# Decoder layer: rotary tables rebuilt per head group on GpSimd, replacing the one table shared by all heads

A Trainium2 kernel in Tile, reviewed for correctness before it was run.

## The reference

~~~python
import numpy as np
import jax
import jax.numpy as jnp
def _softmax(x, axis=-1):
    return jax.nn.softmax(x, axis=axis)
def _gelu(x):
    return jax.nn.gelu(x, approximate=True)
def _silu(x):
    return jax.nn.silu(x)
def _sigmoid(x):
    return jax.nn.sigmoid(x)
def _layernorm(x, axis=-1, eps=1e-05):
    m = jnp.mean(x, axis=axis, keepdims=True)
    v = jnp.var(x, axis=axis, keepdims=True)
    return (x - m) / jnp.sqrt(v + eps)
def _scatter_add(tgt, idx, src, axis=0):
    return tgt.at[idx].add(src)
def _segment_sum(src, seg, n):
    return jax.ops.segment_sum(src, seg, n)
kernel_name = 'mk_decoder_preln_d1_seqx_r4_10c95d'
def setup_inputs(seed: int=0):
    np.random.seed(seed)
    _w = jnp.asarray
    def _rec_inputs():
        import jax
        import jax.numpy as jnp
        _rk = jax.random.key(seed)
        x = 0.0001212 + 1 * jax.random.normal(jax.random.fold_in(_rk, 1), (16, 128, 512), jnp.float32)
        _lenS = 128 - jax.random.randint(jax.random.fold_in(_rk, 7), (16,), 0, max(1, 128 // 4) + 1, jnp.int32)
        _lenS2 = 128 - jax.random.randint(jax.random.fold_in(_rk, 8), (16,), 0, max(1, 128 // 4) + 1, jnp.int32)
        _ctx_2048P = jax.random.normal(jax.random.fold_in(_rk, 11), (16, 16, 512), jnp.float32)
        _ctx_2048c = jax.random.dirichlet(jax.random.fold_in(_rk, 511), 0.3 * jnp.ones((16,), jnp.float32), (16, 128))
        _ctx_2048t = jnp.einsum('bsk,bkd->bsd', _ctx_2048c, _ctx_2048P)
        _ctx_2048t = _ctx_2048t * jax.lax.rsqrt(jnp.mean(jnp.square(_ctx_2048t)) + 1e-12) * 0.953939
        ctx_2048 = 0.000173663 + 1.0001 * (_ctx_2048t + 0.3 * jax.random.normal(jax.random.fold_in(_rk, 611), (16, 128, 512), jnp.float32))
        return (x, ctx_2048)
    x, ctx_2048 = _rec_inputs()
    def _L0_attn_setup():
        import jax, jax.numpy as jnp
        import numpy as np
        B, T, D_MODEL = (2, 512, 512)
        N_HEADS, D_HEAD = (16, 128)
        MAX_SEQ_LEN = 512
        LOGIT_SOFTCAP = 50.0
        EPS = 1e-06
        def precompute_rope(dim, max_seq_len, theta=10000.0):
            freqs = 1.0 / theta ** (np.arange(0, dim, 2, dtype=np.float32) / dim)
            t = np.arange(max_seq_len, dtype=np.float32)
            angles = np.outer(t, freqs)
            return (jnp.asarray(np.cos(angles)), jnp.asarray(np.sin(angles)))
        def rmsnorm(x, w):
            return x * jax.lax.rsqrt(jnp.mean(x * x, axis=-1, keepdims=True) + EPS) * w
        def apply_rope(x, cos, sin):
            n = x.shape[1]
            x1, x2 = (x[..., ::2], x[..., 1::2])
            c = cos[:n][None, :, None, :]
            s = sin[:n][None, :, None, :]
            out = jnp.stack([x1 * c - x2 * s, x1 * s + x2 * c], axis=-1)
            return out.reshape(x.shape)
        key = jax.random.key(seed)
        ks = jax.random.split(key, 6)
        x = jax.random.normal(ks[0], (B, T, D_MODEL), dtype=jnp.float32)
        wq = 0.02 * jax.random.normal(ks[1], (N_HEADS * D_HEAD, D_MODEL), dtype=jnp.float32)
        wk = 0.02 * jax.random.normal(ks[2], (N_HEADS * D_HEAD, D_MODEL), dtype=jnp.float32)
        wv = 0.02 * jax.random.normal(ks[3], (N_HEADS * D_HEAD, D_MODEL), dtype=jnp.float32)
        wo = 0.02 * jax.random.normal(ks[4], (D_MODEL, N_HEADS * D_HEAD), dtype=jnp.float32)
        q_norm_w = jnp.ones((D_HEAD,), dtype=jnp.float32)
        k_norm_w = jnp.ones((D_HEAD,), dtype=jnp.float32)
        rope_cos, rope_sin = precompute_rope(D_HEAD, MAX_SEQ_LEN)
        return {'x': x, 'wq': wq, 'wk': wk, 'wv': wv, 'wo': wo, 'q_norm_w': q_norm_w, 'k_norm_w': k_norm_w, 'rope_cos': rope_cos, 'rope_sin': rope_sin}
    _L0_attn_all = _L0_attn_setup()
    _L0_attn_in = {k: v for k, v in _L0_attn_all.items() if k in ('wq', 'wk', 'wv', 'wo', 'q_norm_w', 'k_norm_w', 'rope_cos', 'rope_sin')}
    del _L0_attn_all
    def _L0_xattn_setup():
        import jax, jax.numpy as jnp
        import numpy as np
        B_DIM, T_DIM, C_DIM = (16, 256, 512)
        def _wkv(w, u, k, v):
            Bn, Tn, Cn = k.shape
            NEG_INF = jnp.float32(-1e+38)
            def step(carry, kv_t):
                p, q, o = carry
                kt, vt = kv_t
                no = jnp.maximum(o, u + kt)
                A = jnp.exp(o - no)
                E = jnp.exp(u + kt - no)
                y = (A * p + E * vt) / (A * q + E)
                no2 = jnp.maximum(w + o, kt)
                A2 = jnp.exp(w + o - no2)
                E2 = jnp.exp(kt - no2)
                return ((A2 * p + E2 * vt, A2 * q + E2, no2), y)
            init = (jnp.zeros((Bn, Cn), k.dtype), jnp.zeros((Bn, Cn), k.dtype), jnp.full((Bn, Cn), NEG_INF, k.dtype))
            kT = jnp.moveaxis(k, 1, 0)
            vT = jnp.moveaxis(v, 1, 0)
            _, yT = jax.lax.scan(step, init, (kT, vT))
            return jnp.moveaxis(yT, 0, 1)
        key = jax.random.key(seed)
        k1, k2, k3, k4 = jax.random.split(key, 4)
        w = -jnp.exp(jax.random.normal(k1, (C_DIM,), jnp.float32))
        u = jax.random.normal(k2, (C_DIM,), jnp.float32)
        k = jax.random.normal(k3, (B_DIM, T_DIM, C_DIM), jnp.float32)
        v = jax.random.normal(k4, (B_DIM, T_DIM, C_DIM), jnp.float32)
        return {'B': B_DIM, 'T': T_DIM, 'C': C_DIM, 'w': w, 'u': u, 'k': k, 'v': v}
    _L0_xattn_all = _L0_xattn_setup()
    _L0_xattn_in = {k: v for k, v in _L0_xattn_all.items() if k in ('w', 'u')}
    del _L0_xattn_all
    def _L0_ffn_setup():
        import jax, jax.numpy as jnp
        import numpy as np
        H, I, E, TOP_K = (512, 352, 16, 6)
        IS = 704
        NORM_TOPK_PROB = False
        def _silu_and_mul(gate_up):
            d = gate_up.shape[-1] // 2
            g, u = (gate_up[..., :d], gate_up[..., d:])
            return jax.nn.silu(g) * u
        key = jax.random.key(seed)
        ks = jax.random.split(key, 6)
        s = 0.02
        return {'x': jax.random.normal(ks[0], (1, 512, H), jnp.float32), 'gate_w': jax.random.normal(ks[1], (E, H), jnp.float32) * s, 'w1': jax.random.normal(ks[2], (E, 2 * I, H), jnp.float32) * s, 'w2': jax.random.normal(ks[3], (E, H, I), jnp.float32) * s, 'shared_w1': jax.random.normal(ks[4], (2 * IS, H), jnp.float32) * s, 'shared_w2': jax.random.normal(ks[5], (H, IS), jnp.float32) * s}
    _L0_ffn_all = _L0_ffn_setup()
    _L0_ffn_in = {k: v for k, v in _L0_ffn_all.items() if k in ('gate_w', 'w1', 'w2', 'shared_w1', 'shared_w2')}
    del _L0_ffn_all
    return {'x': x, 'ctx_2048': ctx_2048, 'L0_attn_wq': _L0_attn_in['wq'], 'L0_attn_wk': _L0_attn_in['wk'], 'L0_attn_wv': _L0_attn_in['wv'], 'L0_attn_wo': _L0_attn_in['wo'], 'L0_attn_q_norm_w': _L0_attn_in['q_norm_w'], 'L0_attn_k_norm_w': _L0_attn_in['k_norm_w'], 'L0_attn_rope_cos': _L0_attn_in['rope_cos'], 'L0_attn_rope_sin': _L0_attn_in['rope_sin'], 'L0_xattn_w': _L0_xattn_in['w'], 'L0_xattn_u': _L0_xattn_in['u'], 'L0_ffn_gate_w': _L0_ffn_in['gate_w'], 'L0_ffn_w1': _L0_ffn_in['w1'], 'L0_ffn_w2': _L0_ffn_in['w2'], 'L0_ffn_shared_w1': _L0_ffn_in['shared_w1'], 'L0_ffn_shared_w2': _L0_ffn_in['shared_w2']}
def reference(x, ctx_2048, L0_attn_wq, L0_attn_wk, L0_attn_wv, L0_attn_wo, L0_attn_q_norm_w, L0_attn_k_norm_w, L0_attn_rope_cos, L0_attn_rope_sin, L0_xattn_w, L0_xattn_u, L0_ffn_gate_w, L0_ffn_w1, L0_ffn_w2, L0_ffn_shared_w1, L0_ffn_shared_w2):
    import jax
    import jax.numpy as jnp
    def _L0_attn_ref(x, wq, wk, wv, wo, q_norm_w, k_norm_w, rope_cos, rope_sin):
        import jax, jax.numpy as jnp
        import numpy as np
        B, T, D_MODEL = (2, 512, 512)
        N_HEADS, D_HEAD = (16, 128)
        MAX_SEQ_LEN = 512
        LOGIT_SOFTCAP = 50.0
        EPS = 1e-06
        def precompute_rope(dim, max_seq_len, theta=10000.0):
            freqs = 1.0 / theta ** (np.arange(0, dim, 2, dtype=np.float32) / dim)
            t = np.arange(max_seq_len, dtype=np.float32)
            angles = np.outer(t, freqs)
            return (jnp.asarray(np.cos(angles)), jnp.asarray(np.sin(angles)))
        def rmsnorm(x, w):
            return x * jax.lax.rsqrt(jnp.mean(x * x, axis=-1, keepdims=True) + EPS) * w
        def apply_rope(x, cos, sin):
            n = x.shape[1]
            x1, x2 = (x[..., ::2], x[..., 1::2])
            c = cos[:n][None, :, None, :]
            s = sin[:n][None, :, None, :]
            out = jnp.stack([x1 * c - x2 * s, x1 * s + x2 * c], axis=-1)
            return out.reshape(x.shape)
        Bx, Tx, _ = x.shape
        scale = D_HEAD ** (-0.5)
        q = (x @ wq.T).reshape(Bx, Tx, N_HEADS, D_HEAD).transpose(0, 2, 1, 3)
        k = (x @ wk.T).reshape(Bx, Tx, N_HEADS, D_HEAD).transpose(0, 2, 1, 3)
        v = (x @ wv.T).reshape(Bx, Tx, N_HEADS, D_HEAD).transpose(0, 2, 1, 3)
        q = rmsnorm(q, q_norm_w)
        k = rmsnorm(k, k_norm_w)
        q = apply_rope(q, rope_cos, rope_sin)
        k = apply_rope(k, rope_cos, rope_sin)
        scores = jnp.einsum('bhtd,bhsd->bhts', q, k) * scale
        scores = LOGIT_SOFTCAP * jnp.tanh(scores / LOGIT_SOFTCAP)
        mask = jnp.triu(jnp.ones((Tx, Tx), dtype=bool), k=1)
        scores = jnp.where(mask[None, None], -jnp.inf, scores)
        attn = jax.nn.softmax(scores, axis=-1)
        out = jnp.einsum('bhts,bhsd->bhtd', attn, v)
        out = out.transpose(0, 2, 1, 3).reshape(Bx, Tx, N_HEADS * D_HEAD)
        return out @ wo.T
    def _L0_xattn_ref(B, T, C, w, u, k, v):
        import jax, jax.numpy as jnp
        import numpy as np
        B_DIM, T_DIM, C_DIM = (16, 256, 512)
        def _wkv(w, u, k, v):
            Bn, Tn, Cn = k.shape
            NEG_INF = jnp.float32(-1e+38)
            def step(carry, kv_t):
                p, q, o = carry
                kt, vt = kv_t
                no = jnp.maximum(o, u + kt)
                A = jnp.exp(o - no)
                E = jnp.exp(u + kt - no)
                y = (A * p + E * vt) / (A * q + E)
                no2 = jnp.maximum(w + o, kt)
                A2 = jnp.exp(w + o - no2)
                E2 = jnp.exp(kt - no2)
                return ((A2 * p + E2 * vt, A2 * q + E2, no2), y)
            init = (jnp.zeros((Bn, Cn), k.dtype), jnp.zeros((Bn, Cn), k.dtype), jnp.full((Bn, Cn), NEG_INF, k.dtype))
            kT = jnp.moveaxis(k, 1, 0)
            vT = jnp.moveaxis(v, 1, 0)
            _, yT = jax.lax.scan(step, init, (kT, vT))
            return jnp.moveaxis(yT, 0, 1)
        return _wkv(w, u, k, v)
    def _L0_ffn_ref(x, gate_w, w1, w2, shared_w1, shared_w2):
        import jax, jax.numpy as jnp
        import numpy as np
        H, I, E, TOP_K = (512, 352, 16, 6)
        IS = 704
        NORM_TOPK_PROB = False
        def _silu_and_mul(gate_up):
            d = gate_up.shape[-1] // 2
            g, u = (gate_up[..., :d], gate_up[..., d:])
            return jax.nn.silu(g) * u
        B, S, Hd = x.shape
        xf = x.reshape(-1, Hd)
        T = xf.shape[0]
        shared_out = _silu_and_mul(xf @ shared_w1.T) @ shared_w2.T
        logits = xf @ gate_w.T
        probs = jax.nn.softmax(logits.astype(jnp.float32), axis=-1)
        routing_weights, selected = jax.lax.top_k(probs, TOP_K)
        if NORM_TOPK_PROB:
            routing_weights = routing_weights / routing_weights.sum(-1, keepdims=True)
        combine = jnp.zeros((T, E), jnp.float32).at[jnp.arange(T)[:, None], selected].add(routing_weights).astype(x.dtype)
        gate_up = jnp.einsum('th,eoh->teo', xf, w1)
        act = _silu_and_mul(gate_up)
        moe_out = jnp.einsum('te,tei,ehi->th', combine, act, w2)
        return (moe_out + shared_out).reshape(B, S, Hd)
    x = x + _L0_attn_ref(_layernorm(x, axis=-1), L0_attn_wq, L0_attn_wk, L0_attn_wv, L0_attn_wo, L0_attn_q_norm_w, L0_attn_k_norm_w, L0_attn_rope_cos, L0_attn_rope_sin)
    x = x + _L0_xattn_ref(16, 128, 512, L0_xattn_w, L0_xattn_u, _layernorm(x, axis=-1), ctx_2048)
    x = x + _L0_ffn_ref(_layernorm(x, axis=-1), L0_ffn_gate_w, L0_ffn_w1, L0_ffn_w2, L0_ffn_shared_w1, L0_ffn_shared_w2)
    return x
_drawn_inputs = setup_inputs
def setup_inputs(seed=0):
    import zlib
    import numpy as np
    out = dict(_drawn_inputs(seed))
    spreads = {'L0_attn_q_norm_w': (1.0, 0.6), 'L0_attn_k_norm_w': (1.0, 0.6)}
    factors = {'L0_ffn_gate_w': 8.0,
     'L0_ffn_w1': 7.157,
     'L0_ffn_w2': 7.185,
     'L0_ffn_shared_w1': 8.0,
     'L0_ffn_shared_w2': 8.0}
    for name, (base, spread) in spreads.items():
        noise = np.random.default_rng([zlib.crc32(name.encode()), seed]).standard_normal(out[name].shape)
        drawn = base * np.exp(spread * noise) if base else spread * noise
        out[name] = jnp.asarray(drawn.astype(out[name].dtype))
    for name, factor in factors.items():
        out[name] = (out[name] * factor).astype(out[name].dtype)
    return out
~~~

## The kernel before

This version gave wrong values:

~~~text
output 0 (16, 128, 512): relative error 1.702e-01 (under 2e-2 is asked for); farthest at (2, 35, 409): -54.67155456542969 for -99.24657440185547
~~~

~~~python
from contextlib import ExitStack
import concourse.bass as bass
import concourse.tile as tile
from concourse import mybir
from concourse.masks import make_identity
from concourse._compat import with_exitstack
F32 = mybir.dt.float32
I32 = mybir.dt.int32
AF = mybir.ActivationFunctionType
ALU = mybir.AluOpType
AX = mybir.AxisListType
PSUM = bass.MemoryType.PSUM
P = 128
B, T, D = 16, 128, 512
NC = D // P
HEADS, DH = 16, 128
HG = 4
NG = HEADS // HG
NE, TOPK = 16, 6
I = 352
NS = 2
IBLK = ((0, 128), (128, 128), (256, 96))
NB = 4
BPB = B // NB
CAP = 50.0
NEG = -1e38
@with_exitstack
def decoder_layer(
    ctx: ExitStack,
    tc: tile.TileContext,
    x: bass.AP,
    vt: bass.AP,
    wqkv: bass.AP,
    wo: bass.AP,
    normw: bass.AP,
    rcos: bass.AP,
    rsin: bass.AP,
    wdec: bass.AP,
    ubon: bass.AP,
    gatew: bass.AP,
    w1: bass.AP,
    w2: bass.AP,
    out: bass.AP,
):
    nc = tc.nc
    const = ctx.enter_context(tc.tile_pool(name="const", bufs=1))
    resid = ctx.enter_context(tc.tile_pool(name="resid", bufs=1))
    small = ctx.enter_context(tc.tile_pool(name="small", bufs=4))
    lnp = ctx.enter_context(tc.tile_pool(name="lnp", bufs=2))
    ident = const.tile([P, P], F32, name="ident")
    make_identity(nc, ident)
    xr = []
    for b in range(B):
        t = resid.tile([P, D], F32, tag=f"x{b}", name=f"x{b}")
        xr.append(t)
    nc.sync.dma_start(out=xr[0], in_=x[0])
    def rsqrt(v, n, tag):
        half = small.tile([P, n], I32, tag=f"{tag}_half", name=f"{tag}_half")
        nc.vector.tensor_scalar(half, v.bitcast(I32), 1, None, op0=ALU.logical_shift_right)
        guess = small.tile([P, n], I32, tag=f"{tag}_guess", name=f"{tag}_guess")
        nc.vector.tensor_scalar(
            guess, half, -1.0, float(0x5F3759DF), op0=ALU.mult, op1=ALU.add
        )
        y = guess.bitcast(F32)
        h = small.tile([P, n], F32, tag=f"{tag}_h", name=f"{tag}_h")
        nc.vector.tensor_scalar(h, v, -0.5, None, op0=ALU.mult)
        for _ in range(3):
            t = small.tile([P, n], F32, tag=f"{tag}_t", name=f"{tag}_t")
            nc.vector.tensor_tensor(t, h, y, ALU.mult)
            nc.vector.tensor_tensor(t, t, y, ALU.mult)
            y2 = small.tile([P, n], F32, tag=f"{tag}_y", name=f"{tag}_y")
            nc.vector.scalar_tensor_tensor(y2, t, 1.5, y, op0=ALU.add, op1=ALU.mult)
            y = y2
        return y
    def layernorm(src):
        st = small.tile([P, 6], F32, tag="ln_st", name="ln_st")
        nc.vector.bn_stats(st, src)
        mv = small.tile([P, 2], F32, tag="ln_mv", name="ln_mv")
        nc.vector.bn_aggr(mv, st)
        v = small.tile([P, 1], F32, tag="ln_v", name="ln_v")
        nc.vector.tensor_scalar(v, mv[:, 1:2], 1e-5, None, op0=ALU.add)
        r = rsqrt(v, 1, "ln")
        xn = lnp.tile([P, D], F32, tag="xn", name="xn")
        nc.vector.tensor_scalar(
            xn, src, mv[:, 0:1], r, op0=ALU.subtract, op1=ALU.mult
        )
        return xn
    def transpose4(ps, src):
        for c in range(4):
            nc.tensor.transpose(ps[:, c, :], src[:, c, :], ident)
    with ExitStack() as att:
        acon = att.enter_context(tc.tile_pool(name="acon", bufs=1))
        wp = att.enter_context(tc.tile_pool(name="wp", bufs=2))
        wk2 = att.enter_context(tc.tile_pool(name="wk2", bufs=2))
        wk1 = att.enter_context(tc.tile_pool(name="wk1", bufs=1))
        ps2 = att.enter_context(tc.tile_pool(name="ps2", bufs=2, space=PSUM))
        ps1 = att.enter_context(tc.tile_pool(name="ps1", bufs=4, space=PSUM))
        def load_group(g):
            wt = wp.tile([P, NC, 3, HG * DH], F32, tag="wqkv", name=f"wqkv{g}")
            for c in range(NC):
                nc.sync.dma_start(out=wt[:, c], in_=wqkv[g, :, c])
            ot = wp.tile([P, HG, D], F32, tag="wo", name=f"wo{g}")
            nc.sync.dma_start(out=ot, in_=wo[g])
            return wt, ot
        wb = acon.tile([P, 2, DH], F32, name="wb")
        nc.sync.dma_start(out=wb, in_=normw.partition_broadcast(P))
        cs = acon.tile([P, 2, DH // 2], F32, name="cs")
        nc.sync.dma_start(out=cs[:, 0], in_=rcos[0:T])
        nc.sync.dma_start(out=cs[:, 1], in_=rsin[0:T])
        weights = {0: load_group(0)}
        for b in range(1, B):
            nc.sync.dma_start(out=xr[b], in_=x[b])
        tc_ = acon.tile([P, 2, DH], F32, name="tc_")
        ts_ = acon.tile([P, 2, DH], F32, name="ts_")
        for s in range(2):
            wv = wb[:, s].rearrange("p (i two) -> p i two", two=2)
            cv = tc_[:, s].rearrange("p (i two) -> p i two", two=2)
            sv = ts_[:, s].rearrange("p (i two) -> p i two", two=2)
            for k in range(2):
                nc.vector.tensor_tensor(cv[:, :, k], wv[:, :, k], cs[:, 0], ALU.mult)
            nc.vector.scalar_tensor_tensor(
                sv[:, :, 0], wv[:, :, 1], -1.0, cs[:, 1], op0=ALU.mult, op1=ALU.mult
            )
            nc.vector.tensor_tensor(sv[:, :, 1], wv[:, :, 0], cs[:, 1], ALU.mult)
        xnT = {}
        def norm_in(b):
            xn = layernorm(xr[b])
            ps = ps1.tile([P, NC, P], F32, tag="b1", name="ps_xn")
            transpose4(ps, xn.rearrange("p (c d) -> p c d", c=NC))
            t = acon.tile([P, NC, P], F32, tag=f"xnT{b}", name=f"xnT{b}")
            nc.scalar.copy(t, ps)
            xnT[b] = t
        def project(g, b):
            wt, _ = weights[g]
            pqk = ps2.tile([P, 2, HG * DH], F32, tag="b2", name="pqk")
            pv = ps1.tile([P, HG * DH], F32, tag="b1", name="pv")
            for m, o in ((0, pqk[:, 0]), (1, pqk[:, 1]), (2, pv)):
                for c in range(NC):
                    nc.tensor.matmul(
                        o, lhsT=xnT[b][:, c, :], rhs=wt[:, c, m, :],
                        start=(c == 0), stop=(c == NC - 1),
                    )
            va = wk2.tile([P, HG, DH + 1], F32, tag="va", name="va")
            nc.gpsimd.memset(va[:, :, DH : DH + 1], 1.0)
            nc.scalar.copy(va[:, :, 0:DH], pv.rearrange("p (h d) -> p h d", h=HG))
            sq = wk1.tile([P, 2 * HG, DH], F32, tag="sq", name="sq")
            nc.scalar.activation(
                sq, pqk.rearrange("p s (h d) -> p (s h) d", h=HG), AF.Square
            )
            ms = small.tile([P, 2 * HG], F32, tag="ms", name="ms")
            nc.vector.tensor_reduce(ms, sq, AX.X, ALU.add)
            nc.vector.tensor_scalar(
                ms, ms, 1.0 / DH, 1e-6, op0=ALU.mult, op1=ALU.add
            )
            r = rsqrt(ms, 2 * HG, "qk")
            qk = wk2.tile([P, 2, HG, DH], F32, tag="qk", name="qk")
            nc.vector.tensor_tensor(
                qk,
                pqk.rearrange("p s (h d) -> p s h d", h=HG),
                tc_.unsqueeze(2).to_broadcast([P, 2, HG, DH]),
                ALU.mult,
            )
            sw = wk1.tile([P, 2, HG, DH], F32, tag="sw", name="sw")
            for k in range(2):
                nc.vector.tensor_tensor(
                    sw.rearrange("p s h (i two) -> p s h i two", two=2)[:, :, :, :, k],
                    pqk.rearrange("p s (h i two) -> p s h i two", h=HG, two=2)[
                        :, :, :, :, 1 - k
                    ],
                    ts_.rearrange("p s (i two) -> p s i two", two=2)[:, :, :, k]
                    .unsqueeze(2)
                    .to_broadcast([P, 2, HG, DH // 2]),
                    ALU.mult,
                )
            nc.gpsimd.tensor_tensor(qk, qk, sw, ALU.add)
            qkf = qk.rearrange("p s h d -> p (s h) d")
            nc.gpsimd.tensor_tensor(
                qkf, qkf, r.unsqueeze(2).to_broadcast([P, 2 * HG, DH]), ALU.mult
            )
            return qk, va
        def attend(g, b, qk, va):
            _, ot = weights[g]
            qkT = []
            for s in range(2):
                ps = ps1.tile([P, HG, P], F32, tag="b1", name="ps_qkT")
                transpose4(ps, qk[:, s])
                t = wk2.tile([P, HG, P], F32, tag=f"qkT{s}", name=f"qkT{s}")
                nc.scalar.copy(t, ps)
                qkT.append(t)
            psc = ps1.tile([P, HG, T], F32, tag="b1", name="psc")
            for h in range(HG):
                nc.tensor.matmul(
                    psc[:, h, :], lhsT=qkT[1][:, h, :], rhs=qkT[0][:, h, :],
                    start=True, stop=True,
                )
            pr = wk2.tile([P, HG, T], F32, tag="pr", name="pr")
            nc.scalar.activation(pr, psc, AF.Tanh, scale=DH ** -0.5 / CAP)
            nc.scalar.activation(pr, pr, AF.Exp, scale=CAP)
            nc.gpsimd.affine_select(
                out=pr, in_=pr, pattern=[[0, HG], [1, T]], compare_op=ALU.is_ge,
                fill=0.0, base=0, channel_multiplier=-1,
            )
            po = ps2.tile([P, 2, HG * DH], F32, tag="b2", name="po")
            pov = po[:, :, 0 : 2 * (DH + 1)].rearrange("p a (h d) -> p a h d", h=2)
            for h in range(HG):
                nc.tensor.matmul(
                    pov[:, h // 2, h % 2, :], lhsT=pr[:, h, :], rhs=va[:, h, :],
                    start=True, stop=True,
                )
            rd = small.tile([P, 2, 2, 1], F32, tag="rd", name="rd")
            nc.vector.reciprocal(rd, pov[:, :, :, DH : DH + 1])
            o = wk2.tile([P, HG, DH], F32, tag="o", name="o")
            nc.vector.tensor_tensor(
                o.rearrange("p (a h) d -> p a h d", a=2),
                pov[:, :, :, 0:DH],
                rd.to_broadcast([P, 2, 2, DH]),
                ALU.mult,
            )
            ps = ps1.tile([P, HG, P], F32, tag="b1", name="ps_oT")
            transpose4(ps, o)
            oT = wk2.tile([P, HG, P], F32, tag="oT", name="oT")
            nc.scalar.copy(oT, ps)
            pp = ps1.tile([P, D], F32, tag="b1", name="pp")
            for h in range(HG):
                nc.tensor.matmul(
                    pp, lhsT=oT[:, h, :], rhs=ot[:, h, :],
                    start=(h == 0), stop=(h == HG - 1),
                )
            nc.vector.tensor_tensor(xr[b], pp, xr[b], ALU.add)
        norm_in(0)
        norm_in(1)
        units = [(g, b) for g in range(NG) for b in range(B)]
        ahead = project(*units[0])
        for n, (g, b) in enumerate(units):
            if g == 0 and b + 2 < B:
                norm_in(b + 2)
            if b == 1 and g + 1 < NG:
                weights[g + 1] = load_group(g + 1)
            now = ahead
            if n + 1 < len(units):
                ahead = project(*units[n + 1])
            attend(g, b, *now)
    fcon = ctx.enter_context(tc.tile_pool(name="fcon", bufs=1))
    fw = ctx.enter_context(tc.tile_pool(name="fw", bufs=2))
    rk = ctx.enter_context(tc.tile_pool(name="rk", bufs=2))
    fa = ctx.enter_context(tc.tile_pool(name="fa", bufs=2))
    pgu = ctx.enter_context(tc.tile_pool(name="pgu", bufs=4, space=PSUM))
    pdn = ctx.enter_context(tc.tile_pool(name="pdn", bufs=2, space=PSUM))
    prk = ctx.enter_context(tc.tile_pool(name="prk", bufs=2, space=PSUM))
    def load_expert(e):
        a = fw.tile([P, NC, 2 * I], F32, tag="w1", name=f"w1_{e}")
        for c in range(0, NC, 2):
            nc.sync.dma_start(out=a[:, c : c + 2], in_=w1[e, :, c : c + 2])
        d = fw.tile([P, len(IBLK), D], F32, tag="w2", name=f"w2_{e}")
        nc.sync.dma_start(
            out=d[:, 0:2], in_=w2[e, 0:256].rearrange("(k p) n -> p k n", p=P)
        )
        nc.sync.dma_start(out=d[:96, 2], in_=w2[e, 256:I])
        return a, d
    wc = fcon.tile([P, NC], F32, name="wc")
    nc.sync.dma_start(out=wc, in_=wdec)
    uc = fcon.tile([P, NC], F32, name="uc")
    nc.sync.dma_start(out=uc, in_=ubon)
    gw = fcon.tile([P, NC, NE], F32, name="gw")
    nc.sync.dma_start(out=gw, in_=gatew)
    T1 = T + 1
    wscan = fcon.tile([P, NC, T1], F32, name="wscan")
    nc.gpsimd.memset(wscan, NEG)
    nc.vector.tensor_copy(wscan[:, :, 1:T1], wc.unsqueeze(2).to_broadcast([P, NC, T]))
    lower = fcon.tile([P, NE, NE], F32, name="lower")
    nc.gpsimd.memset(lower, 1.0)
    nc.gpsimd.affine_select(
        out=lower, in_=lower, pattern=[[1, NE], [-1, NE]], compare_op=ALU.is_gt,
        fill=0.0, base=0, channel_multiplier=0,
    )
    sets = []
    for s in range(2):
        row = []
        for name, first in (("k", NEG), ("a2", 0.0), ("e2", 0.0), ("ev", 0.0)):
            t = fcon.tile([P, NC, T1], F32, tag=f"{name}{s}", name=f"{name}{s}")
            nc.gpsimd.memset(t[:, :, 0:1], first)
            row.append(t)
        sets.append(row)
    xT = [
        fcon.tile([P, NC, BPB * T], F32, tag=f"xT{j}", name=f"xT{j}") for j in range(NB)
    ]
    comb = {}
    def flat(t):
        return t.rearrange("p c t -> p (c t)")
    def recur(b):
        kt, a2, e2, ev = sets[b % 2]
        k, prev, cur = kt[:, :, 1:T1], slice(0, T), slice(1, T1)
        v = rk.tile([P, NC, T], F32, tag="v", name="v")
        nc.sync.dma_start(out=v, in_=vt[b])
        xn = layernorm(xr[b])
        ps = prk.tile([P, NC, T], F32, tag="rk", name="ps_k")
        transpose4(ps, xn.rearrange("p (c d) -> p c d", c=NC))
        nc.scalar.copy(k, ps)
        o = rk.tile([P, NC, T1], F32, tag="o", name="o_st")
        nc.vector.tensor_tensor_scan(
            flat(o), flat(wscan), flat(kt), 0.0, op0=ALU.add, op1=ALU.max
        )
        ta = rk.tile([P, NC, T], F32, tag="ta", name="ta")
        nc.gpsimd.tensor_tensor(ta, wscan[:, :, cur], o[:, :, prev], ALU.add)
        nc.gpsimd.tensor_tensor(ta, ta, o[:, :, cur], ALU.subtract)
        nc.scalar.activation(a2[:, :, cur], ta, AF.Exp)
        te = rk.tile([P, NC, T], F32, tag="te", name="te")
        nc.gpsimd.tensor_tensor(te, k, o[:, :, cur], ALU.subtract)
        nc.scalar.activation(e2[:, :, cur], te, AF.Exp)
        nc.gpsimd.tensor_tensor(ev[:, :, cur], e2[:, :, cur], v, ALU.mult)
        p = rk.tile([P, NC, T1], F32, tag="p", name="p_st")
        nc.vector.tensor_tensor_scan(
            flat(p), flat(a2), flat(ev), 0.0, op0=ALU.mult, op1=ALU.add
        )
        q = rk.tile([P, NC, T1], F32, tag="q", name="q_st")
        nc.vector.tensor_tensor_scan(
            flat(q), flat(a2), flat(e2), 0.0, op0=ALU.mult, op1=ALU.add
        )
        uk = rk.tile([P, NC, T], F32, tag="uk", name="uk")
        nc.gpsimd.tensor_tensor(
            uk, k, uc.unsqueeze(2).to_broadcast([P, NC, T]), ALU.add
        )
        no = rk.tile([P, NC, T], F32, tag="no", name="no")
        nc.vector.tensor_tensor(no, o[:, :, prev], uk, ALU.max)
        A = rk.tile([P, NC, T], F32, tag="A", name="A")
        nc.vector.tensor_tensor(A, o[:, :, prev], no, ALU.subtract)
        nc.scalar.activation(A, A, AF.Exp)
        nc.vector.tensor_tensor(uk, uk, no, ALU.subtract)
        nc.scalar.activation(uk, uk, AF.Exp)
        num = rk.tile([P, NC, T], F32, tag="num", name="num")
        nc.vector.tensor_tensor(num, A, p[:, :, prev], ALU.mult)
        nc.gpsimd.tensor_tensor(v, v, uk, ALU.mult)
        nc.vector.tensor_tensor(num, num, v, ALU.add)
        nc.vector.tensor_tensor(A, A, q[:, :, prev], ALU.mult)
        nc.vector.tensor_tensor(A, A, uk, ALU.add)
        nc.vector.reciprocal(A, A)
        nc.vector.tensor_tensor(num, num, A, ALU.mult)
        ps = prk.tile([P, NC, P], F32, tag="rk", name="ps_y")
        transpose4(ps, num)
        nc.vector.tensor_tensor(
            xr[b], ps.rearrange("p c d -> p (c d)"), xr[b], ALU.add
        )
        j, i = b // BPB, b % BPB
        xn = layernorm(xr[b])
        ps = prk.tile([P, NC, P], F32, tag="rk", name="ps_x")
        transpose4(ps, xn.rearrange("p (c d) -> p c d", c=NC))
        tok = slice(i * T, (i + 1) * T)
        nc.scalar.copy(xT[j][:, :, tok], ps)
        pl = prk.tile([P, NE], F32, tag="rk", name="pl")
        for c in range(NC):
            nc.tensor.matmul(
                pl, lhsT=xT[j][:, c, tok], rhs=gw[:, c, :],
                start=(c == 0), stop=(c == NC - 1),
            )
        mx = small.tile([P, 1], F32, tag="mx", name="mx")
        nc.vector.tensor_reduce(mx, pl, AX.X, ALU.max, negate=True)
        pe = small.tile([P, NE], F32, tag="pe", name="pe")
        sm = small.tile([P, 1], F32, tag="sm", name="sm")
        nc.scalar.activation(pe, pl, AF.Exp, bias=mx, accum_out=sm)
        nc.vector.reciprocal(sm, sm)
        nc.vector.tensor_scalar(pe, pe, sm, None, op0=ALU.mult)
        other = pe.unsqueeze(1).to_broadcast([P, NE, NE])
        own = pe.unsqueeze(2).to_broadcast([P, NE, NE])
        gt = rk.tile([P, NE, NE], F32, tag="gt", name="gt")
        nc.vector.tensor_tensor(gt, other, own, ALU.is_gt)
        eq = rk.tile([P, NE, NE], F32, tag="eq", name="eq")
        nc.vector.tensor_tensor(eq, other, own, ALU.is_equal)
        nc.gpsimd.tensor_tensor(eq, eq, lower, ALU.mult)
        nc.gpsimd.tensor_tensor(gt, gt, eq, ALU.add)
        rank = small.tile([P, NE], F32, tag="rank", name="rank")
        nc.vector.tensor_reduce(rank, gt, AX.X, ALU.add)
        cb = fcon.tile([P, NE], F32, tag=f"comb{b}", name=f"comb{b}")
        nc.vector.scalar_tensor_tensor(
            cb, rank, float(TOPK), pe, op0=ALU.is_lt, op1=ALU.mult
        )
        comb[b] = cb
    def ffn(e, j, w):
        a, d = w
        act = fa.tile([P, len(IBLK), BPB * T], F32, tag="act", name="act")
        for n, (i0, m) in enumerate(IBLK):
            pg = pgu.tile([P, BPB * T], F32, tag="gu", name="pg")
            pu = pgu.tile([P, BPB * T], F32, tag="gu", name="pu")
            for o, base in ((pg, i0), (pu, I + i0)):
                for c in range(NC):
                    nc.tensor.matmul(
                        o[:m], lhsT=a[:, c, base : base + m], rhs=xT[j][:, c, :],
                        start=(c == 0), stop=(c == NC - 1),
                    )
            sg = fa.tile([P, BPB * T], F32, tag="sg", name="sg")
            nc.scalar.activation(sg[:m], pg[:m], AF.Silu)
            nc.vector.tensor_tensor(act[:m, n, :], pu[:m], sg[:m], ALU.mult)
        for i in range(BPB):
            b = j * BPB + i
            po = pdn.tile([P, D], F32, tag="dn", name="po")
            for n, (i0, m) in enumerate(IBLK):
                nc.tensor.matmul(
                    po, lhsT=act[:m, n, i * T : (i + 1) * T], rhs=d[:m, n, :],
                    start=(n == 0), stop=(n == len(IBLK) - 1),
                )
            if e < NS:
                nc.vector.tensor_tensor(xr[b], po, xr[b], ALU.add)
            else:
                nc.vector.scalar_tensor_tensor(
                    xr[b], po, comb[b][:, e - NS : e - NS + 1], xr[b],
                    op0=ALU.mult, op1=ALU.add,
                )
            if e == NS + NE - 1:
                nc.sync.dma_start(out=out[b], in_=xr[b])
    def recur_block(j):
        for i in range(BPB):
            recur(j * BPB + i)
    ws = [load_expert(e) for e in range(NS)]
    recur_block(0)
    for j in range(NB):
        if j + 1 < NB:
            recur_block(j + 1)
        for e in range(NS):
            ffn(e, j, ws[e])
    for e in range(NS, NS + NE):
        w = load_expert(e)
        for j in range(NB):
            ffn(e, j, w)
def kernel(
    x, ctx_2048, L0_attn_wq, L0_attn_wk, L0_attn_wv, L0_attn_wo, L0_attn_q_norm_w,
    L0_attn_k_norm_w, L0_attn_rope_cos, L0_attn_rope_sin, L0_xattn_w, L0_xattn_u,
    L0_ffn_gate_w, L0_ffn_w1, L0_ffn_w2, L0_ffn_shared_w1, L0_ffn_shared_w2,
):
    import numpy as np
    import concourse.bacc as bacc
    from concourse.bass_utils import run_bass_kernel_spmd
    n = np.asarray
    def heads(w):
        return n(w).reshape(NG, HG * DH, NC, P).transpose(0, 3, 2, 1)
    qkv = np.stack([heads(L0_attn_wq), heads(L0_attn_wk), heads(L0_attn_wv)], axis=3)
    wo = n(L0_attn_wo).reshape(D, NG, HG, DH).transpose(1, 3, 2, 0)
    s1 = n(L0_ffn_shared_w1).reshape(2, NS, I, D).transpose(1, 0, 2, 3).reshape(NS, 2 * I, D)
    w1 = np.concatenate([s1, n(L0_ffn_w1)], axis=0)
    w1 = w1.reshape(NS + NE, 2 * I, NC, P).transpose(0, 3, 2, 1)
    s2 = n(L0_ffn_shared_w2).reshape(D, NS, I).transpose(1, 2, 0)
    w2 = np.concatenate([s2, n(L0_ffn_w2).transpose(0, 2, 1)], axis=0)
    arrays = {
        "x": n(x),
        "vt": n(ctx_2048).reshape(B, T, NC, P).transpose(0, 3, 2, 1),
        "wqkv": qkv,
        "wo": wo,
        "normw": np.stack([n(L0_attn_q_norm_w), n(L0_attn_k_norm_w)]),
        "rcos": n(L0_attn_rope_cos),
        "rsin": n(L0_attn_rope_sin),
        "wdec": n(L0_xattn_w).reshape(NC, P).T,
        "ubon": n(L0_xattn_u).reshape(NC, P).T,
        "gatew": n(L0_ffn_gate_w).reshape(NE, NC, P).transpose(2, 1, 0),
        "w1": w1,
        "w2": w2,
    }
    nc = bacc.Bacc("TRN2", target_bir_lowering=False, num_devices=1)
    feed, args = {}, []
    for name, a in arrays.items():
        a = np.ascontiguousarray(a)
        feed[f"in_{name}"] = a
        args.append(
            nc.dram_tensor(
                f"in_{name}", a.shape, mybir.dt.from_np(a.dtype), kind="ExternalInput"
            ).ap()
        )
    args.append(nc.dram_tensor("out_0", (B, T, D), F32, kind="ExternalOutput").ap())
    with tile.TileContext(nc) as tc:
        decoder_layer(tc, *args)
    r = run_bass_kernel_spmd(nc, [feed], core_ids=[0])
    return r.results[0]["out_0"]
~~~

## The change

The reference calls `apply_rope` after the head transpose, so `x.shape[1]` is the head count and row h of the cosine and sine tables belongs to head h, not to token position. The change loads the four table rows of each head group, broadcasts them over all 128 partitions, and multiplies them by the q and k norm weights on GpSimd into `tcos` and `tsin`. `project` then reads these tables directly, without a broadcast over heads. Tables for group g+1 are built beside its weights, two groups deep.

~~~diff
--- before.py
+++ after.py
@@ -103,26 +103,36 @@
             nc.sync.dma_start(out=ot, in_=wo[g])
             return wt, ot
         wb = acon.tile([P, 2, DH], F32, name="wb")
         nc.sync.dma_start(out=wb, in_=normw.partition_broadcast(P))
-        cs = acon.tile([P, 2, DH // 2], F32, name="cs")
-        nc.sync.dma_start(out=cs[:, 0], in_=rcos[0:T])
-        nc.sync.dma_start(out=cs[:, 1], in_=rsin[0:T])
+        wbv = wb.rearrange("p s (i two) -> p s i two", two=2)
+        def load_angles(g):
+            cs = wk1.tile([P, 2, HG, DH // 2], F32, tag="cs", name=f"cs{g}")
+            for k, src in enumerate((rcos, rsin)):
+                nc.sync.dma_start(
+                    out=cs[:, k], in_=src[g * HG : (g + 1) * HG].partition_broadcast(P)
+                )
+            neg = wk1.tile([P, HG, DH // 2], F32, tag="neg", name=f"neg{g}")
+            nc.gpsimd.tensor_scalar(neg, cs[:, 1], -1.0, None, op0=ALU.mult)
+            tcos = wp.tile([P, 2, HG, DH], F32, tag="tcos", name=f"tcos{g}")
+            tsin = wp.tile([P, 2, HG, DH], F32, tag="tsin", name=f"tsin{g}")
+            cv = tcos.rearrange("p s h (i two) -> p s h i two", two=2)
+            sv = tsin.rearrange("p s h (i two) -> p s h i two", two=2)
+            for s in range(2):
+                for k in range(2):
+                    own, other = (
+                        wbv[:, s, :, n].unsqueeze(1).to_broadcast([P, HG, DH // 2])
+                        for n in (k, 1 - k)
+                    )
+                    nc.gpsimd.tensor_tensor(cv[:, s, :, :, k], cs[:, 0], own, ALU.mult)
+                    nc.gpsimd.tensor_tensor(
+                        sv[:, s, :, :, k], cs[:, 1] if k else neg, other, ALU.mult
+                    )
+            return tcos, tsin
+        angles = {0: load_angles(0)}
         weights = {0: load_group(0)}
         for b in range(1, B):
             nc.sync.dma_start(out=xr[b], in_=x[b])
-        tc_ = acon.tile([P, 2, DH], F32, name="tc_")
-        ts_ = acon.tile([P, 2, DH], F32, name="ts_")
-        for s in range(2):
-            wv = wb[:, s].rearrange("p (i two) -> p i two", two=2)
-            cv = tc_[:, s].rearrange("p (i two) -> p i two", two=2)
-            sv = ts_[:, s].rearrange("p (i two) -> p i two", two=2)
-            for k in range(2):
-                nc.vector.tensor_tensor(cv[:, :, k], wv[:, :, k], cs[:, 0], ALU.mult)
-            nc.vector.scalar_tensor_tensor(
-                sv[:, :, 0], wv[:, :, 1], -1.0, cs[:, 1], op0=ALU.mult, op1=ALU.mult
-            )
-            nc.vector.tensor_tensor(sv[:, :, 1], wv[:, :, 0], cs[:, 1], ALU.mult)
         xnT = {}
         def norm_in(b):
             xn = layernorm(xr[b])
             ps = ps1.tile([P, NC, P], F32, tag="b1", name="ps_xn")
@@ -131,8 +141,9 @@
             nc.scalar.copy(t, ps)
             xnT[b] = t
         def project(g, b):
             wt, _ = weights[g]
+            tcos, tsin = angles[g]
             pqk = ps2.tile([P, 2, HG * DH], F32, tag="b2", name="pqk")
             pv = ps1.tile([P, HG * DH], F32, tag="b1", name="pv")
             for m, o in ((0, pqk[:, 0]), (1, pqk[:, 1]), (2, pv)):
                 for c in range(NC):
@@ -156,9 +167,9 @@
             qk = wk2.tile([P, 2, HG, DH], F32, tag="qk", name="qk")
             nc.vector.tensor_tensor(
                 qk,
                 pqk.rearrange("p s (h d) -> p s h d", h=HG),
-                tc_.unsqueeze(2).to_broadcast([P, 2, HG, DH]),
+                tcos,
                 ALU.mult,
             )
             sw = wk1.tile([P, 2, HG, DH], F32, tag="sw", name="sw")
             for k in range(2):
@@ -166,11 +177,9 @@
                     sw.rearrange("p s h (i two) -> p s h i two", two=2)[:, :, :, :, k],
                     pqk.rearrange("p s (h i two) -> p s h i two", h=HG, two=2)[
                         :, :, :, :, 1 - k
                     ],
-                    ts_.rearrange("p s (i two) -> p s i two", two=2)[:, :, :, k]
-                    .unsqueeze(2)
-                    .to_broadcast([P, 2, HG, DH // 2]),
+                    tsin.rearrange("p s h (i two) -> p s h i two", two=2)[:, :, :, :, k],
                     ALU.mult,
                 )
             nc.gpsimd.tensor_tensor(qk, qk, sw, ALU.add)
             qkf = qk.rearrange("p s h d -> p (s h) d")
@@ -234,8 +243,9 @@
         for n, (g, b) in enumerate(units):
             if g == 0 and b + 2 < B:
                 norm_in(b + 2)
             if b == 1 and g + 1 < NG:
+                angles[g + 1] = load_angles(g + 1)
                 weights[g + 1] = load_group(g + 1)
             now = ahead
             if n + 1 < len(units):
                 ahead = project(*units[n + 1])
~~~

## The check

The check is the build for the chip, then a run in the instruction-level simulator with its race detector on. The run must end, and the outputs must be finite and agree with the reference within bounds. The ways it can end:

A. it passes
B. a data race: two accesses to the same memory (SBUF, PSUM or DRAM) that nothing orders, a PSUM bank conflict among them
C. a semaphore race: a wait that different increments can meet, or an increment or clear that is not ordered with a wait and can change what the wait sees
D. deadlock or hang: instructions wait on each other for ever, whether the build finds the cycle, the simulator stops, or the run times out
E. NaN or inf turns up in an output or on the way
F. wrong values: finite, but they differ from the reference by more than the check allows
G. a read of memory that was never written or still holds another tile's data, or an access out of bounds
H. the build refuses the kernel: no space, an operand or instruction that the hardware rules do not allow, or a check of the builder such as low-precision accumulation
I. the chip stops the program with an error

## The review, before the run

**Does the new indexing match the reference?** q and k are `(B, 16, T, 128)` when `apply_rope` runs, so `cos[:n][None, :, None, :]` is `(1, 16, 1, 64)`. The angle depends on the head only. `src[g * HG : (g + 1) * HG].partition_broadcast(P)` gives `[P, 4, 64]`. Host packing `reshape(NG, HG * DH, NC, P)` puts head 4g+h at slot h of group g, so rows and heads agree.

**Rotation signs.**
- For k=0, `tsin` holds -sin·w[2i+1] and multiplies `pqk[..., 1]`, giving -x2·s.
- For k=1, it holds sin·w[2i] and multiplies `pqk[..., 0]`, giving x1·s.
- `tcos` holds cos·w at the element's own index. The RMS factor is per token and head, so applying `r` afterwards is legal.

**Initialisation.** s×k covers both planes and both parities over all h and i. Every element of `tcos` and `tsin` is written. `neg` and both halves of `cs` are written before they are read.

**Slots.**
- `tcos`/`tsin` have two slots. Group 2's tables are built at unit 17, and the last reader of group 0's tables is `project(0, 15)`, issued at unit 14. Group 3 follows the same pattern at unit 33.
- `cs` and `neg` have one slot each. Their only readers are the GpSimd products of the same `load_angles` call, which need nothing later in program order. The sync-queue load of the next `cs` therefore waits on work already issued.
- No cycle with the weight loads: those of group g+1 wait on `project(g - 1, 15)` and `attend(g - 1, 15)`, both earlier than the request.

**Ordering.** The DMA into `cs`, GpSimd reads, GpSimd writes of `tcos` and Vector reads in `project` all go through pool tiles, so Tile supplies the waits. `neg` is written and read by GpSimd on the same partitions. No semaphore is written by hand.

**SBUF during attention, bytes per partition.**
- Identity 512, residual 32768, small about 2.7K (under 10K with generous padding), `xn` 4096.
- `acon`: 1024 + 32768.
- `wp`: 49152 + 16384 + 8192 + 8192 = 81920.
- `wk2`: about 32.8K.
- `wk1`: 4096 + 4096 + 2048 + 1024 = 11264.
- The sum is about 199.9K bytes, or about 207K with the generous padding. The Trainium skill's "SBUF — State Buffer" page puts usable space at about 208 KiB. It fits, but this is the tightest number in the change.

**PSUM.** Unchanged: `b2` takes 2×2 banks and `b1` takes 4, eight in all. GpSimd touches only SBUF here; every PSUM read stays on Vector or Scalar.

**Operand shapes.** The GpSimd operands are `[P, 4, 64]`, some of them with inner step 2 or a zero-step head dimension. `tcos` matches `pqk` as `[P, 2, 4, 128]`, and the `tsin` parity view is `[P, 2, 4, 64]`. The generator unpack yields exactly two APs. `gpsimd.tensor_scalar` is a call the old version did not make; it is an ordinary elementwise form with an immediate.

**Could another value fault remain?**
- Causal mask keeps t-s ≥ 0. Uncentred exp is bounded by e^50.
- The WKV scans reset through column 0 (NEG, or zeros).
- `v` is overwritten only after `ev` is formed.
- Rank ties go to the lower index, as in `top_k`.
- The shared-expert split keeps gate and up halves paired.
- Layernorm uses population variance with eps 1e-5.
- Norm weights with log-spread 0.6 give scores a spread near 2, so position angles in place of head angles change attention appreciably. That plausibly accounts for the old 0.17 error, including rerouted experts. fp32 rounding could reroute only near-tied tokens, with little weight in the total.

**Least trust.** The attention-phase SBUF total, then the new GpSimd table build.

Chances: A 0.89, B 0.01, C 0.01, D 0.02, E 0.01, F 0.03, G 0.01, H 0.02, I 0.00.

Forecast: A.

## The result

The version passed the check.

## Why

The two runs decide the main point. The version before reached the value comparison and failed it with "relative error 1.702e-01". The version after passes, and the diff touches only the rotary tables and the reads of them, so how those tables were formed was the fault.

**The axis.** The reference transposes q and k to (batch, head, token, dim) before `apply_rope`, which takes `n = x.shape[1]`. That is 16, the head count, and `cos[:n][None, :, None, :]` places it on the head axis. The old `rcos[0:T]` put table row t on partition t, and partitions hold tokens. The new `src[g * HG : (g + 1) * HG].partition_broadcast(P)` puts rows 4g to 4g+3 in the free dimension, the same on every partition. The host packs head 4g+h into slot h of group g, so table row and head agree. The pass does not test that match. q and k of one head take the same row, so the rotation cancels in their product, and another row used for both would give the same scores up to rounding (not run). Token rows do not cancel, because q and k then stand at different positions.

**Sign and parity.** With k=0, `cs[:, 1] if k else neg` selects the negated sine and `other` is the odd norm weight. `project` multiplies that by `pqk[..., 1 - k]`, the odd element, which is -x2·s. With k=1 it gives x1·s. The norm weight therefore belongs to the element being multiplied, not to the destination. Using `own` in the sine line would have kept shapes and finiteness and spoiled only values, because the norm weights are spread by `'L0_attn_q_norm_w': (1.0, 0.6)` (not run).

**Table slots.** `tcos` and `tsin` sit in `wp`, which has two buffers.
- Group 1's tables are requested at unit 1, when the second slot is free.
- Group 2's are requested at unit 17. They need group 0's slot, whose last reader `project(0, 15)` is issued at unit 14.
- Group 3's are requested at unit 33. Group 1's last reader `project(1, 15)` is issued at unit 30.

Every release thus lies earlier in code than the request. With one buffer, the request at unit 1 would stand before `project(0, 2)` to `project(0, 15)`, which still read the held tile. The new table would wait for readers that come later in code, some with GpSimd work of their own behind it (not run).

**Staging slots.** `cs` and `neg` have one buffer each in `wk1`. Their readers are the products inside the same `load_angles` call, so the next load waits only for earlier work. The waits between DMA, GpSimd and Vector come from the tile accesses; the kernel sets no semaphore by hand.

**Space.** The attention pools total about 199,840 bytes per partition, with small tiles padded to 32 bytes. That is 16,896 more than before: 16,384 for the double-buffered tables and 3,072 for staging, less 2,560 for the tables removed. The Trainium skill's "SBUF — State Buffer" page gives about 208 KiB usable. Giving `cs` and `neg` four buffers instead of one would add 9,216 bytes and leave only about 4 KB by this count (not run).

**Operands.** The first product in `project` reads `pqk` from PSUM and `tcos` from SBUF, so only one input is in PSUM. The GpSimd operations of the table build touch SBUF only.

**Not settled.** The passing run prints no relative error, so the margin under 2e-2 is unknown. How the old error spread through attention, WKV and expert routing to (2, 35, 409) was not measured. The exact SBUF layout is not printed either.

## On a chip

The pass leaves open whether the chip's own activation results move near-tied experts across the top-6 boundary. The skill page "ScalarE: Activation LUTs" gives exp a budget of 400 ULP and describes it as far from fp32-exact, and nothing shown compares the simulator with it. Nothing shown times the GpSimd table build on a chip.

## The review in hindsight

The review was right, and the deciding step came first: "The angle depends on the head only." It took the transpose in the reference before `apply_rope` and read `x.shape[1]` as the head count. It then followed the same index through the host packing to the table slot.

The second useful step was counting slots in trips: "Group 2's tables are built at unit 17, and the last reader of group 0's tables is `project(0, 15)`, issued at unit 14." That closed the deadlock suspicion with numbers.

It called the axis fault only a plausible source of the old 0.17 error, and supported that by estimating the score spread. Given that reading alone could not fix the size of the error, the caution was fair; the run has since confirmed it. It named the SBUF total as the least trusted place and worked it out instead of leaving it as a worry. It did not note that rotating q and k of one head by the same angles cancels in their product, so the match of table row to head that it checked does not reach the output beyond rounding.

## What to carry to other kernels

When a helper takes a length from `x.shape[1]` and broadcasts over that axis, work out the layout at the call, after any transpose, before deciding whether a table follows tokens or heads. The run with the table on the token axis was finite, finished, and wrong by 0.17.

When such a table grows from one copy to one per group, recount two things: the bytes per partition, and for every slot whether its last reader comes before the next request in code order. When a norm weight is folded into a rotation table, check for each parity that it belongs to the element being multiplied.
